# A change to a kernel

A Trainium2 kernel in raw Bass. Each change is traced through the code before it is run; then its result is given, and at the end why.

## The inputs

From the reference program:

~~~python
kernel_name = 'mk_early_fusion_embed_d2_tok_img768_r4_c01d93'
~~~

The reference program's inputs, by name, type and shape:

~~~text
x: float32 [16, 3, 112, 112]
x_txt: int32 [16, 77]
mask_BS_i1_0: int32 [16, 77]
L0_tok_W: float32 [192, 3840]
L0_tok_b: float32 [192]
L0_tok_gamma: float32 [192]
L0_tok_beta: float32 [192]
L0_txt_word_emb: float32 [30522, 192]
L0_txt_pos_emb: float32 [128, 192]
L0_txt_type_emb: float32 [2, 192]
L0_txt_ln_gamma: float32 [192]
L0_txt_ln_beta: float32 [192]
L0_attn_proj: float32 [64, 16]
L0_attn_ln1_g: float32 [192]
L0_attn_ln1_b: float32 [192]
L0_attn_ln2_g: float32 [192]
L0_attn_ln2_b: float32 [192]
L0_attn_W1: float32 [192, 768]
L0_attn_b1: float32 [768]
L0_attn_W2: float32 [768, 192]
L0_attn_b2: float32 [192]
L0_ffn_enc_w: float32 [192, 64]
L0_ffn_enc_b: float32 [64]
L0_ffn_sw_w: float32 [64, 8]
L0_ffn_sw_b: float32 [8]
L0_ffn_w1: float32 [8, 192, 64]
L0_ffn_b1: float32 [8, 64]
L0_ffn_w2: float32 [8, 64, 192]
L0_ffn_b2: float32 [8, 192]
L1_attn_W_q: float32 [192, 192]
L1_attn_W_k: float32 [192, 192]
L1_attn_W_v: float32 [192, 192]
L1_attn_W_o: float32 [192, 192]
L1_ffn_frac: float32 [2, 256]
L1_ffn_Wq: float32 [192, 192]
L1_ffn_bq: float32 [192]
L1_ffn_Wk: float32 [192, 192]
L1_ffn_bk: float32 [192]
L1_ffn_Wv: float32 [192, 192]
L1_ffn_bv: float32 [192]
L1_ffn_Wo: float32 [192, 192]
L1_ffn_bo: float32 [192]
L1_ffn_gamma: float32 []
L1_ffn_ln1_g: float32 [192]
L1_ffn_ln1_b: float32 [192]
L1_ffn_ln2_g: float32 [192]
L1_ffn_ln2_b: float32 [192]
L1_ffn_Wg: float32 [4, 192]
L1_ffn_bg: float32 [4]
L1_ffn_W1: float32 [4, 192, 768]
L1_ffn_b1: float32 [4, 768]
L1_ffn_W2: float32 [4, 768, 192]
L1_ffn_b2: float32 [4, 192]
~~~

## The kernel

This version passes the check below. Parts that the changes do not touch are left out, as marked.

~~~python
from contextlib import ExitStack
import concourse.bass as bass
from concourse import mybir
F32 = mybir.dt.float32
BF16 = mybir.dt.bfloat16
I32 = mybir.dt.int32
ALU = mybir.AluOpType
ACT = mybir.ActivationFunctionType
AX = mybir.AxisListType
B = 16
TI = 49
TT = 77
T = TI + TT
D = 192
KC = 96
NK = D // KC
HEADS = 12
HD = D // HEADS
HPC = KC // HD
PAD = 32
QB = 4
NQ = HEADS // QB
SB = NQ * T
VB = 5
LEAD = B + 2
FILL = -1
M = 64
F = 768
FC = F // 128
HK = 64
NH = D // HK
FP = FC // 2
G = 4
GT = G * T
NG = B // G
E0 = 8
R0 = 64
C0 = E0 * R0 // 128
E1 = 4
PF = 6
SHIFTS = 4
TA = 128
TB = D - TA
ONE = HD + 2
XP = 5
TQ = T + 1
(V_L1G, V_L1B, V_L2G, V_L2B, V_FB2, V_N1G, V_N1B, V_N2G, V_N2B) = range(9)
def program(nc, p1, tokw, tok_b, ids, types, word_emb, type_emb, rows_in, text_in, eps_in, vecs, favor_in, f_w1, f_b1, f_w2,
            enc_w, sw_w, x_w1, x_b1, x_w2, x_b2, a_w, g_w, gate_w, gate_bias, m_w1, m_b1, m_w2, m_b2, gamma,
            rope, ident_in, centre_in, same_in, causal_in, expand_in, iota_in, out):
    with ExitStack() as ctx:
        def sb(name, shape, dt=F32):
            return ctx.enter_context(nc.sbuf_tensor(name, shape, dt))
        def sem(name):
            return ctx.enter_context(nc.semaphore(name))
        bank = ctx.enter_context(nc.psum_tensor("bank", [128, 8, 512], F32))
        stream = sb("stream", [T, B, D])
        x1w = sb("x1", [T, B, D + 1])
        x1 = x1w[:, :, 0:D]
        vec = sb("vec", [T, 9, D])
        ident = sb("ident", [128, 128])
        identb = sb("identb", [128, 128], BF16)
        causal = sb("causal", [T, 3 * T], BF16)
        centre = sb("centre", [T, T])
        same = sb("same", [128, QB * HD])
        ropes = sb("ropes", [T, 2, D])
        iota8 = sb("iota8", [T, E0])
        expand = sb("expand", [E0, E0 * R0], BF16)
        ones = sb("ones", [HEADS, T])
        halves = sb("halves", [T, 2, B])
        xs = sb("xs", [T, G, D])
        xt = sb("xt", [KC + 1, 2, NK, T])
        ot = sb("ot", [KC + 1, 2, NK, T])
        fbuf = sb("fbuf", [128, 4 * F])
        xhid = fbuf[:, 0:C0 * GT].rearrange("p (f t) -> p f t", f=C0)
        xsn = fbuf[0:T, C0 * GT:C0 * GT + G * D].rearrange("p (t d) -> p t d", t=G)
        gamma_sb = sb("gamma_sb", [T, 1])
# ... lines 78 to 83 stand in the diff
        w_f2 = sb("w_f2", [128, FC, D])
        w_enc = sb("w_enc", [KC + 1, NK, R0])
        w_sw = sb("w_sw", [R0 + 1, E0])
        w_x1 = sb("w_x1", [KC, NK, E0 * R0])
        w_xb1 = sb("w_xb1", [128, C0])
        w_x2 = sb("w_x2", [128, C0, D])
        w_xb2 = sb("w_xb2", [E0, D])
        w_a = sb("w_a", [KC, NK, 4 * D])
        w_g = sb("w_g", [KC + 1, NK, 4 * D])
        w_gate = sb("w_gate", [128, NH, E1])
        gate_b = sb("gate_b", [T, E1])
        w_mb1 = sb("w_mb1", [128, E1, FC])
        w_mb2 = sb("w_mb2", [E1, D])
        w_m1 = sb("w_m1", [128, E1, NH, FP, 128])
        w_m2 = sb("w_m2", [128, E1, FC, D])
        work = sb("work", [128, PF * 5 * D])
        tokw_sb = work[:].rearrange("p (c s d) -> p c s d", c=PF, s=5)
        p1_all = sb("p1_sb", [128, 2 * PF * G * 64])
        grids = p1_all[:].rearrange("p (u c n y x) -> p u c n y x", u=2, c=PF, n=G, y=8)
        ids_sb = sb("ids_sb", [TT, B], I32)
        types_sb = sb("types_sb", [T, B], I32)
        typef = sb("typef", [T, B])
        tokb = sb("tokb", [128, 2])
        typerows = sb("typerows", [T, 2, D])
        rowtab = sb("rowtab", [T, 3, D])
        textrow = sb("textrow", [T, 1])
        epsrow = sb("epsrow", [T, 1])
        hid = work[:, 0:FC * GT].rearrange("p (f t) -> p f t", f=FC)
        acc = work[0:T, FC * GT:FC * GT + G * D].rearrange("p (t d) -> p t d", t=G)
        twice = work[0:T, FC * GT + G * D:FC * GT + 3 * G * D].rearrange("p (t c r d) -> p t c r d", t=G, c=NH, r=2)
        xt3 = sb("xt3", [128, NH, GT])
        st = sb("st", [T, B, 6])
        mean = sb("mean", [T, B])
        rstd = sb("rstd", [T, B])
        var = sb("var", [T, B])
        msum = sb("msum", [T, B])
        mdif = sb("mdif", [T, B])
        def statistics(name):
            return {part: sb(name + part, [T, B, 6] if part == "st" else [T, B])
                    for part in ("st", "mean", "var", "msum", "mdif", "rstd", "back")}
        raw = statistics("raw")
        emb = statistics("emb")
        mid = statistics("mid")
        rstd2 = sb("rstd2", [T, B])
        scale2 = sb("scale2", [T, B])
        back2 = sb("back2", [T, B])
        sq = sb("sq", [T, 2, D])
        ssum = sb("ssum", [T, 3, HEADS])
        mq = sb("mq", [T, HEADS])
        kmax = sb("kmax", [HEADS, 1])
        kdiag = sb("kdiag", [HEADS, HEADS])
        ek = fbuf[0:T, 0:2 * F].rearrange("p (u s m) -> p u s m", u=2, s=2)
        qp = fbuf[:, 2 * F:2 * F + 4 * NQ * TQ].rearrange("p (u s c n) -> p u s c n", u=2, s=2, c=NQ)
        xpad = sb("xpad", [T, XP, HEADS, PAD])
        xht = sb("xht", [128, SB])
        xsh = sb("xsh", [128, SB])
        cb = sb("cb", [128, HEADS // 2, 2 * PAD])
        osf = sb("osf", [128, SB])
        rden = sb("rden", [T, 2, HEADS])
        at = sb("at", [T, 2, D])
        pads = p1_all[0:T, 0:3 * 2 * HEADS * PAD].rearrange("p (u a h d) -> p u a h d", u=3, a=2, d=PAD)
        qpt = p1_all[:, 2304:2304 + SB]
        osb = p1_all[:, 2688:2688 + SB]
        prt = work[0:T, 0:2 * QB * SB].rearrange("p (u j n) -> p u j n", u=2, j=QB)
        qk2 = work[0:T, 3072:3072 + 2 * D]
        qkt = work[:, 3456:3456 + 3 * 2 * SB].rearrange("p (u a n) -> p u a n", u=3, a=2)
        vpad = sb("vpad", [T, VB, HEADS, PAD])
        seam = sb("seam", [128, 4 * NK * T])
        xtc = seam[0:KC + 1].rearrange("p (u a c t) -> p u a c t", u=2, a=2, c=NK)
        xtg = seam[0:KC + 1].rearrange("p (c t) -> p c t", c=NK)
        fx = seam[0:T, 0:2 * D].rearrange("p (u d) -> p u d", u=2)
        tokt = seam[:, 2 * D:2 * D + G * TI * 3 // 2]
        cbd = sb("cbd", [128, NQ, QB * HD])
        cq = sb("cq", [T, HEADS, HD])
        smax = sb("smax", [T, HEADS])
# ... lines 159 to 174 left out
        def S(name):
            if name not in sems:
                sems[name] = sem(name)
            return sems[name]
        early = [(ident[:], ident_in[0]), (w_f[:], favor_in), (rowtab[:], rows_in), (typerows[:], type_emb.partition_broadcast(T)),
# ... lines 180 to 218 left out
        def _(pool):
# ... lines 220 to 234 left out
            rs = [0]
            def inverse_deviation(P, n, lo=0):
                rs[0] += 1
                pool.wait_ge(S("var_ready"), rs[0])
                nc.gpsimd.tensor_tensor(rstd[0:P, lo:lo + n], var[0:P, lo:lo + n], halves[0:P, 0, 0:n], ALU.pow).then_inc(S("rstd_ready"), 1)
# ... lines 240 to 248 left out
            def causal_slot(s):
                if inside(s + 5):
                    attention_tokens("a", s + 5)
                if inside(s):
                    probs = prt[:, s % 2].rearrange("p j (c t) -> p (j c) t", t=T)
                    pool.wait_ge(S("a_p"), s + 1)
                    nc.gpsimd.affine_select(probs, probs, [[0, HEADS], [1, T]], ALU.is_ge, 0.0, base=0,
                                            channel_multiplier=-1).then_inc(S("a_sel"), 1)
            def standard_slot(s):
                if inside(s + 2):
                    pool.wait_ge(S("g_var"), s + 3)
                    nc.gpsimd.tensor_tensor(zstd[:], zvar[:], halves[:, 1, 0:HEADS], ALU.pow).then_inc(S("g_std"), 1)
                if inside(s + 5):
                    attention_tokens("g", s + 5)
            def power(x, source, dst, n, k, name):
                pool.wait_ge(S(name + "_var"), n + 1)
                nc.gpsimd.tensor_tensor(dst[:, G * k:G * k + G], source[:, G * k:G * k + G], halves[:, 0, 0:G], ALU.pow).then_inc(S(name + "_rstd"), 1)
            steps = [0]
            def raw_power(k):
                power(raw, raw["var"], raw["rstd"], k, k % NG, "raw")
            def emb_power(k):
                power(emb, emb["back"], emb["rstd"], 2 * k, k, "emb")
            def second_power(k):
                power(emb, back2, rstd2, 2 * k + 1, k, "emb")
            def mid_power(k):
                power(mid, mid["var"], mid["rstd"], k, k, "mid")
            def kernel_residual(k):
                pool.wait_ge(S("f_at"), k + 1)
                pool.wait_ge(S("f_x1"), k + 1)
                nc.gpsimd.tensor_tensor(x1[:, k, :], x1[:, k, :], at[:, 0, :], ALU.add).then_inc(S("f_x1sum"), 1)
                nc.gpsimd.tensor_tensor(stream[:, k, :], stream[:, k, :], vec[:, V_FB2, :], ALU.add).then_inc(S("pool_step"), 1)
                steps[0] += 1
                pool.wait_ge(S("f_x1sum"), k + 1)
                pool.wait_ge(S("pool_step"), steps[0])
                nc.gpsimd.tensor_tensor(stream[:, k, :], stream[:, k, :], x1[:, k, :], ALU.add).then_inc(S("f_sum"), 1)
            def kernel_tokens(k):
                x = fx[:, k % 2, :]
                pool.wait_ge(S("f_xs"), k + 1)
                nc.gpsimd.tensor_tensor(x, x, vec[:, V_L1G, :], ALU.mult).then_inc(S("pool_step"), 1)
                steps[0] += 1
                pool.wait_ge(S("pool_step"), steps[0])
                if inside(k - XP):
                    pool.wait_ge(S("f_ctx"), k - XP + 1)
                padded = xpad[:, k % XP, :, 0:HD]
                nc.gpsimd.tensor_tensor(padded, x.rearrange("p (h d) -> p h d", d=HD),
                                        vec[:, V_L1B, :].rearrange("p (h d) -> p h d", d=HD), ALU.add).then_inc(S("f_xp"), 1)
                pool.wait_ge(S("f_xp"), k + 1)
                if inside(k - 2):
                    pool.wait_ge(S("f_ss"), k - 1)
                nc.gpsimd.tensor_tensor(sq[:, k % 2, :].rearrange("p (h d) -> p h d", d=HD), padded, padded, ALU.mult).then_inc(S("f_sq"), 1)
            def features_floor(k):
                pool.wait_ge(S("f_ekexp"), k + 1)
                keys = ek[:, k % 2].rearrange("p s m -> p (s m)")
                nc.gpsimd.tensor_tensor(keys, keys, feps[0:T].to_broadcast([T, F]), ALU.add).then_inc(S("f_ek"), 1)
            def kernel_slot(s):
                if s % G == 1 and 0 < (s + 7) // G < NG:
                    raw_power((s + 7) // G)
                if s % G == 3 and 0 < (s + 5) // G < NG:
                    emb_power((s + 5) // G)
                if s % G == 2 and inside(s - 6):
                    mid_power((s - 6) // G)
                if inside(s - 1):
                    kernel_residual(s - 1)
                if s % G == 3 and 0 < (s + 5) // G < NG:
                    second_power((s + 5) // G)
                if inside(s + 1):
                    features_floor(s + 1)
                if inside(s + 4):
                    kernel_tokens(s + 4)
            raw_power(0)
            emb_power(0)
            second_power(0)
            pool.wait_ge(S("vec_in"), 16)
            for s in range(-4, B + 3):
                kernel_slot(s)
            pool.wait_ge(S("tok_mm"), NG)
            nc.gpsimd.memset(pads, 0.0).then_inc(S("pool_const"), 1)
            pool.wait_ge(S("pool_const"), 8)
            for u in range(3):
                nc.gpsimd.memset(pads[:, u, 1, :, HD:HD + 1], -1.0).then_inc(S("pool_const"), 1)
            for g in range(NG):
# ... lines 330 to 338 stand in the diff
                    pool.wait_ge(S("rstd_ready"), rs[0])
                causal_slot(s)
                if s >= G + 2 and (s - 2) % G == 0 and inside(s - G - 2):
                    inverse_deviation(T, G, s - G - 2)
                    pool.wait_ge(S("rstd_ready"), rs[0])
                standard_slot(s - LEAD)
            inverse_deviation(T, B)
            with pool.Fori(0, NG) as g:
                pool.wait_ge(S("m_var"), g + 1)
                nc.gpsimd.tensor_tensor(rstd[:, 0:G], var[:, 0:G], halves[:, 0, 0:G], ALU.pow).then_inc(S("m_rstd"), 1)
        @block.vector
        def _(dve):
            count = {"n": 0, "i": None, "per": 0, "c": 0}
            def enter(i, per):
                count.update(i=i, per=per, c=0)
            def leave(trips):
                assert count["c"] == count["per"], count
                count.update(n=count["n"] + trips * count["per"], i=None, c=0)
            def done(ins):
                ins.then_inc(S("dve_step"), 1)
                if count["i"] is None:
                    count["n"] += 1
                    dve.wait_ge(S("dve_step"), count["n"])
                else:
                    count["c"] += 1
                    dve.wait_ge(S("dve_step"), count["i"] * count["per"] + (count["n"] + count["c"]))
            stats = [0]
            norms = [0]
            def moments(P, n, eps, chain, lo=0):
                st_, mean_, var_, msum_, mdif_ = (x[0:P, lo:lo + n] for x in (st, mean, var, msum, mdif))
                nc.vector.tensor_tensor(msum_, st_[:, :, 1], st_[:, :, 4], ALU.add)
                nc.vector.tensor_tensor(mdif_, st_[:, :, 1], st_[:, :, 4], ALU.subtract)
                chain(nc.vector.tensor_tensor(var_, st_[:, :, 2], st_[:, :, 5], ALU.add))
                nc.vector.tensor_scalar(mean_, msum_, 0.5, None, ALU.mult)
                chain(nc.vector.scalar_tensor_tensor(mdif_, mdif_, 0.25, mdif_, ALU.mult, ALU.mult))
                chain(nc.vector.scalar_tensor_tensor(var_, var_, 1.0 / D, mdif_, ALU.mult, ALU.add))
                return nc.vector.tensor_scalar(var_, var_, eps, None, ALU.add)
            def count_row(P, src, b):
                nc.vector.bn_stats(st[0:P, b, :], src[0:P, b, :]).then_inc(S("stats"), 1)
            def count_rows(P, n, src, lo):
                for b in range(n):
                    count_row(P, src, lo + b)
                stats[0] += n
            def deviations(P, n, eps, lo=0):
                norms[0] += 1
                dve.wait_ge(S("stats"), stats[0])
                moments(P, n, eps, done, lo).then_inc(S("var_ready"), 1)
                return norms[0]
            def norm_stats(P, n, src, eps, lo=0):
                count_rows(P, n, src, lo)
                dve.wait_ge(S("rstd_ready"), deviations(P, n, eps, lo))
            def counted_norms():
                stats[0] += B
                dve.wait_ge(S("rstd_ready"), deviations(T, B, 1e-5))
            def normalise(dst, src, P, b):
                return nc.vector.tensor_scalar(dst, src, mean[0:P, bass.ts(b, 1)], rstd[0:P, bass.ts(b, 1)],
                                               ALU.subtract, ALU.mult)
            nc.vector.memset(xt[KC:KC + 1], 1.0).then_inc(S("dve_const"), 1)
            nc.vector.memset(ot[KC:KC + 1], 1.0).then_inc(S("dve_const"), 1)
            nc.vector.memset(enct[R0:R0 + 1], 1.0).then_inc(S("dve_const"), 1)
            nc.vector.memset(x1w[:, :, D:D + 1], 1.0).then_inc(S("dve_const"), 1)
            done(nc.vector.memset(vpad[:], 0.0))
            nc.vector.memset(vpad[:, :, :, HD:HD + 1], 1.0).then_inc(S("dve_const"), 1)
            nc.vector.memset(cb[:], 0.0).then_inc(S("dve_const"), 1)
            nc.vector.memset(onehot[:], 0.0).then_inc(S("dve_const"), 1)
            done(nc.vector.memset(stream[0:TI], 0.0))
            for shift, (c, lo, hi) in ((1, (0, 0, 128)), (1, (1, 0, 64)), (2, (1, 64, 128)), (2, (2, 0, 128)),
                                       (3, (3, 0, 128)), (3, (4, 0, 64)), (4, (4, 64, 128)), (4, (5, 0, 128))):
                dve.wait_ge(S(f"tok_in{c // 2}"), 32)
                w = tokw_sb[lo:hi, c, shift, :]
                nc.vector.tensor_tensor(w, w, tokw_sb[lo:hi, c, 0, :], ALU.add).then_inc(S("tokw_ready"), 1)
            dve.wait_ge(S("early_in"), 16 * len(early))
            nc.vector.tensor_scalar(w_f[:], w_f[:], HD ** -0.25, None, ALU.mult).then_inc(S("tokw_ready"), 1)
            nc.vector.tensor_copy(typef[:], types_sb[:])
            done(nc.vector.scalar_tensor_tensor(rowtab[:, 0, :], typerows[:, 0, :], textrow[:, 0:1], rowtab[:, 0, :], ALU.mult, ALU.add))
# ... lines 414 to 486 left out
            def key_max(k):
                dve.wait_ge(S("f_mqt"), k + 1)
                done(nc.vector.tensor_reduce(kmax[:], bank[0:HEADS, 0, 0:T], AX.X, ALU.max))
                nc.vector.tensor_scalar(kdiag[:], ident[0:HEADS, 0:HEADS], kmax[:], None, ALU.mult).then_inc(S("f_kd"), 1)
# ... lines 491 to 511 left out
            def gelu_normalise(g):
                dve.wait_ge(S("mid_rstd"), g + 1)
                if g > 0:
                    dve.wait_ge(S("n_xs"), 2 * g)
# ... lines 516 to 527 left out
            def doubled(shift, r):
                nc.vector.tensor_tensor(twice[:, :, :, r, :], xs[:].rearrange("p t (c d) -> p t c d", d=HK),
                                        vec[:, shift, :].rearrange("p (c d) -> p c d", d=HK).unsqueeze(1).to_broadcast([T, G, NH, HK]),
                                        ALU.add).then_inc(S("n_xs"), 1)
# ... lines 532 to 611 left out
            def doubled_tokens(g, scale, shift):
                dve.wait_ge(S("n_xs"), 2 * (NG + g))
# ... lines 614 to 649 left out
            def routed_sums(k):
                dve.wait_ge(S("x_y"), k + 1)
                for t in range(G):
                    b = G * k + t
                    nc.vector.scalar_tensor_tensor(stream[:, b, :], bank[0:T, out_bank(k, t), t % 2 * D:(t % 2 + 1) * D], pmax[:, t:t + 1],
                                                   stream[:, b, :], ALU.mult, ALU.add).then_inc(S("x_sum"), 1)
                dve.wait_ge(S("x_sum"), G * k + G)
# ... lines 657 to 731 left out
            def causal_slot(s):
                if inside(s + 1):
                    row_max("a", s + 1, 0)
                if inside(s - 2):
                    residual("a", s - 2)
                if inside(s + 1):
                    row_max("a", s + 1, 1)
                if inside(s - 1):
                    attended("a", s - 1)
                if inside(s + 3):
                    rotate(s + 3)
                if inside(s - 2):
                    count_attended("a", s - 2)
# ... lines 745 to 793 left out
            for s in range(FILL, B + 2 + LEAD):
                causal_slot(s)
# ... lines 796 to 855 left out
        def _(act):
# ... lines 857 to 886 left out
            def gelu_pair(g, p):
                act.wait_ge(S("n_hmm"), FP * g + p + 1)
                for h in range(2):
                    f = 2 * p + h
                    nc.scalar.activation(hid[:, f, :], bank[:, 2 + h, 0:GT], ACT.Gelu, bias=w_fb1[:, f:f + 1]).then_inc(S("n_hid"), 1)
# ... lines 892 to 939 left out
            def routed_hidden(k, c):
                act.wait_ge(S("x_hmm"), C0 * k + c + 1)
                nc.scalar.activation(xhid[:, c, :], bank[:, hidden_bank(k, c), 0:GT], ACT.Gelu, bias=w_xb1[:, c:c + 1]).then_inc(S("x_hid"), 1)
            def network_slot(s):
# ... lines 944 to 947 left out
                if s == NG:
                    causal_slot(-4)
                if s < NG:
                    gelu_pair(s, 1)
                if s > 0:
                    encoded(s - 1)
                if s == NG:
                    causal_slot(-3)
                if s < NG:
                    gelu_pair(s, 2)
                if s > 0:
                    route_exponentials(s - 1)
                if s == NG:
                    causal_slot(-2)
                if s > 0:
                    routed_hidden(s - 1, 0)
                if s + 1 < NG:
                    gelu_tokens(s + 1, 0)
                    gelu_tokens(s + 1, 1)
                if s > 0:
                    routed_hidden(s - 1, 1)
                    routed_hidden(s - 1, 2)
                if s + 1 < NG:
                    gelu_tokens(s + 1, 2)
                    gelu_tokens(s + 1, 3)
                if s > 0:
                    routed_hidden(s - 1, 3)
            def take_heads(n, k):
                act.wait_ge(S(n + "_qktmm"), k + 1)
                nc.scalar.copy(qkt[:, k % 3, 0, :], bank[:, 5, 0:SB])
                nc.scalar.copy(qkt[:, k % 3, 1, :], bank[:, 7, 0:SB]).then_inc(S(n + "_qkt"), 1)
            def take_output(n, k):
                act.wait_ge(S(n + "_pv"), k + 1)
                nc.scalar.copy(osb, bank[:, 6, 0:SB]).then_inc(S(n + "_osb"), 1)
            def exponentials(n, k):
                act.wait_ge(S(n + "_st"), k + 1)
                nc.scalar.activation(prt[:, k % 2], bank[0:T, 0:QB, 0:SB], ACT.Exp,
                                     scale=HD ** -0.5 if n == "a" else 1.0).then_inc(S(n + "_p"), 1)
            def take_shifted(n, k):
                act.wait_ge(S(n + "_qpmm"), k + 1)
                nc.scalar.copy(qpt, bank[:, 5, 0:SB]).then_inc(S(n + "_qpt"), 1)
            def take_attended(n, k):
                act.wait_ge(S(n + "_otmm"), k + 1)
                nc.scalar.copy(ot[0:KC, 0, :, :], bank[0:KC, 6, 0:NK * T].rearrange("p (c t) -> p c t", c=NK)).then_inc(S(n + "_ot"), 1)
            def causal_slot(s):
                if inside(s + 2):
                    take_heads("a", s + 2)
                if inside(s + 3):
                    act.wait_ge(S("a_vmm"), s + 4)
                    nc.scalar.copy(vpad[:, (s + 3) % VB, :, 0:HD], bank[0:T, 4, 256:256 + D].rearrange("p (h d) -> p h d", d=HD)).then_inc(S("a_v"), 1)
                if inside(s + 4):
                    act.wait_ge(S("a_xtmm"), s + 5)
                    nc.scalar.copy(xt[0:KC, s % 2, :, :], bank[0:KC, 4, 0:NK * T].rearrange("p (c t) -> p c t", c=NK)).then_inc(S("a_xt"), 1)
                if inside(s - 1):
                    take_output("a", s - 1)
                if inside(s):
                    exponentials("a", s)
                if inside(s + 1):
                    take_shifted("a", s + 1)
                if inside(s - 1):
                    take_attended("a", s - 1)
            def standard_slot(s):
                if inside(s + 2):
                    take_heads("g", s + 2)
                if inside(s - 1):
                    take_output("g", s - 1)
                if inside(s + 4):
                    act.wait_ge(S("g_xtmm"), s + 5)
                    nc.scalar.copy(xtc[:, s % 2].rearrange("p a c t -> p (a c t)"), bank[0:KC + 1, 4, 0:2 * NK * T]).then_inc(S("g_xt"), 1)
                if inside(s):
                    exponentials("g", s)
                if inside(s - 1):
                    take_attended("g", s - 1)
                if inside(s + 3):
                    act.wait_ge(S("g_qvmm"), s + 4)
                    nc.scalar.copy(pads[:, s % 3, 0, :, 0:HD], bank[0:T, 4, 0:D].rearrange("p (h d) -> p h d", d=HD)).then_inc(S("g_qv"), 1)
# ... lines 1024 to 1029 stand in the diff
            for s in range(FILL, B + 2 + LEAD):
                causal_slot(s)
                standard_slot(s - LEAD)
            def mixture_slot(g):
                for e in range(E1):
                    if e == 1:
                        act.wait_ge(S("m_lg"), g + 1)
                        nc.scalar.activation(lg[:, :, 0:E1], lg[:, :, 0:E1], ACT.Exp).then_inc(S("m_exp"), 1)
                    for f in range(FC):
                        pair = FP * (E1 * g + e) + f // 2
                        act.wait_ge(S("n_hmm"), FP * NG + pair + 1)
                        nc.scalar.activation(hid[:, f, :], bank[:, 2 + 4 * (pair % 2) + f % 2, 0:GT], ACT.Relu, bias=w_mb1[:, e, f:f + 1]).then_inc(S("n_hid"), 1)
                if g + 1 < NG:
                    doubled_tokens(g + 1)
            doubled_tokens(0)
            for g in range(NG):
                mixture_slot(g)
        @block.tensor
        def _(pe):
            mm = nc.tensor.matmul
            def image_product(k, w, grid, part, dy, dx, first, last):
                if part == 0:
                    return mm(bank[:, 5 if k == 1 else 4, 0:G * TI], w[:, 0:TA], grid[:, :, dy:dy + 7, dx:dx + 7], start=first, stop=last,
                              skip_group_check=True)
                for q in range(2):
                    ins = mm(bank[TB * q:TB * q + TB, 5 if k == 1 else 4, G * TI:G * TI * 3 // 2], w[:, TA:D],
                             grid[:, 2 * q:2 * q + 2, dy:dy + 7, dx:dx + 7], start=first, stop=last, skip_group_check=True)
                return ins
            def image_products(k, lo, hi):
                taps = ((1, 1), (1, 0), (0, 1), (0, 0))
                for n in range(lo, hi):
                    part, c, shift = n // (PF * SHIFTS), (n % (PF * SHIFTS)) // SHIFTS, n % SHIFTS
                    if n == 0:
                        if k > 1:
                            pe.wait_ge(S("tok_sb"), 2)
                        if k > 2:
                            pe.wait_ge(S("tok_in"), 2 * k)
                        pe.wait_ge(S("p1_in1" if k % 2 else "tok_in0"), 16 * ((k + 1) // 2) if k % 2 else 48)
                    dy, dx = taps[shift]
                    ins = image_product(k, tokw_sb[:, c, 1 + shift, :], grids[:, k % 2, c], part, dy, dx, n % (PF * SHIFTS) == 0,
                                        n % (PF * SHIFTS) == PF * SHIFTS - 1)
                if hi == 2 * PF * SHIFTS:
                    ins.then_inc(S("tok_mm"), 1)
            def first_image_products():
                taps = ((1, 1), (1, 0), (0, 1), (0, 0))
                for u in range(PF // 2):
                    pe.wait_ge(S(f"tok_in{u}"), 32)
                    pe.wait_ge(S("tokw_ready"), (3, 5, 8)[u])
                    for c in (2 * u, 2 * u + 1):
                        for part in range(2):
                            for shift in range(SHIFTS):
                                dy, dx = taps[shift]
                                ins = image_product(0, tokw_sb[:, c, 1 + shift, :], grids[:, 0, c], part, dy, dx, c == 0 and shift == 0 and part == 0,
                                                    c == PF - 1 and shift == SHIFTS - 1)
                ins.then_inc(S("tok_mm"), 1)
            def images_back(k, p):
                pe.wait_ge(S("tok_sb"), 2 * k + 2)
                if k > 0:
                    pe.wait_ge(S("tok_in"), 2 * k if k == 1 else 2 * k + p)
                back = bank[0:TI, 4 if k > 1 else 3 + 4 * p]
                for i in range(2):
                    n = 2 * p + i
                    nc.tensor.transpose(back[:, i * D:i * D + TA], tokt[:, n * TI:(n + 1) * TI], ident[:])
                    rows = slice(TB * p, TB * p + TB)
                    ins = nc.tensor.transpose(back[:, i * D + TA:(i + 1) * D], tokt[rows, (G + i) * TI:(G + i + 1) * TI], ident[rows, rows])
                ins.then_inc(S("tok_back"), 1)
            first_image_products()
            pe.wait_ge(S("early_in"), 16 * len(early))
            pe.wait_ge(S("dve_const"), 7)
            pe.wait_ge(S("pool_const"), 7)
            image_products(1, 0, 8)
            images_back(0, 0)
            images_back(0, 1)
            image_products(1, 8, 2 * PF * SHIFTS)
            image_products(2, 0, 8)
# ... lines 1105 to 1108 left out
            def key_transposes(k, name):
                for c in range(NQ):
                    ins = nc.tensor.transpose(bank[:, 0, c * T:(c + 1) * T],
                                              xpad[:, k % XP, QB * c:QB * c + QB, :].rearrange("p h d -> p (h d)"), ident[0:T, 0:T])
# ... lines 1113 to 1132 left out
            def kernel_slot(s):
# ... lines 1134 to 1138 left out
                if inside(s + 2):
                    pe.wait_ge(S("f_mq"), 2 * s + 6)
                    nc.tensor.transpose(bank[0:HEADS, 0, 0:T], mq[:], ident[0:T, 0:T]).then_inc(S("f_mqt"), 1)
# ... lines 1142 to 1188 left out
                if inside(s):
                    pe.wait_ge(S("f_osb"), s + 1)
                    for c in range(NQ):
                        ins = nc.tensor.transpose(bank[0:T, 7, c * 128:(c + 1) * 128], osf[:, c * T:(c + 1) * T], ident[:])
                    ins.then_inc(S("f_ob"), 1)
            def gelu_tokens(g, t):
                pe.wait_ge(S("n_xs"), 2 * g + 2)
# ... lines 1196 to 1199 left out
                for c in range(NH):
                    ins = nc.tensor.transpose(bank[:, t % 2 if g else 4, c * T:(c + 1) * T], twice[:, t, c, :, :].rearrange("p r d -> p (r d)"), ident[0:T, 0:T])
# ... lines 1202 to 1215 left out
            def gelu_outputs(g, pair):
                if g > 1:
                    pe.wait_ge(S("x_sum"), G * (g - 1))
# ... lines 1219 to 1226 left out
            def route_tokens(k):
                pe.wait_ge(S("x_xs"), k + 1)
                for c in range(NK):
                    for t in range(G):
                        ins = nc.tensor.transpose(bank[0:KC, c, t * T:(t + 1) * T], xsn[:, t, c * KC:(c + 1) * KC], ident[0:T, 0:T])
                ins.then_inc(S("x_xtmm"), 1)
            def doubled_tokens(g, ts):
                pe.wait_ge(S("n_xs"), 2 * (NG + g) + 2)
                for t in ts:
                    if t >= 2:
                        pe.wait_ge(S("n_xt"), B + G * g + t - 1)
                    for c in range(NH):
                        ins = nc.tensor.transpose(bank[:, t % 2, c * T:(c + 1) * T], twice[:, t, c, :, :].rearrange("p r d -> p (r d)"), ident[0:T, 0:T])
                    ins.then_inc(S("n_xtmm"), 1)
            def hidden_pair(w, p, pair):
                pe.wait_ge(S("n_hid"), FC * NG + 2 * max(pair - 1, 0))
                for c in range(NH):
                    for h in range(2):
                        rows = slice(HK * h, HK * h + HK)
                        ins = mm(bank[:, 2 + 4 * (pair % 2) + h, 0:GT], w[rows, c, p, :], xt3[rows, c, :], start=(c == 0), stop=(c == NH - 1))
                ins.then_inc(S("n_hmm"), 1)
            def outputs(w, t, chunks):
                for f in range(FC):
                    if t == 0:
                        pe.wait_ge(S("n_hid"), FC * NG + chunks + f + 1)
                    ins = mm(bank[0:T, 4 + t // 2, t % 2 * D:(t % 2 + 1) * D], hid[:, f, t * T:(t + 1) * T], w[:, f, :], start=(f == 0), stop=(f == FC - 1))
                ins.then_inc(S("n_y"), 1)
            def encode(k):
                pe.wait_ge(S("x_xt"), k + 1)
                pe.wait_ge(S("tail_ready"), 1)
                for c in range(NK):
                    kc = KC + (c == NK - 1)
                    ins = mm(bank[0:R0, 0, 0:GT], w_enc[0:kc, c, :], xtg[0:kc, c, :], start=(c == 0), stop=(c == NK - 1))
                ins.then_inc(S("x_encmm"), 1)
            def logits(k):
                pe.wait_ge(S("x_enc"), k + 1)
                for t in range(G):
                    ins = mm(bank[0:T, 1, t * E0:(t + 1) * E0], enct[:, t * T:(t + 1) * T], w_sw[:], start=True, stop=True)
                ins.then_inc(S("x_logits"), 1)
            def routes(k):
                pe.wait_ge(S("x_onehot"), k + 1)
                for t in range(G):
                    ins = nc.tensor.transpose(bank[0:E0, 0, t * T:(t + 1) * T], onehot[:, t, :], ident[0:T, 0:T])
                ins.then_inc(S("x_oht"), 1)
            def routed_hidden(k, c):
                if c == 0:
                    pe.wait_ge(S("f_at"), B)
                    pe.wait_ge(S("x_ohts"), k + 1)
                    if k == NG - 1:
                        pe.wait_ge(S("x_masked"), C0 * k)
                if c >= 2:
                    pe.wait_ge(S("x_hid"), C0 * k + c - 1)
                    pe.wait_ge(S("x_masked"), C0 * k + c - 1)
                for h in range(NK):
                    ins = mm(bank[:, hidden_bank(k, c), 0:GT], w_x1[:, h, c * 128:(c + 1) * 128], xtg[0:KC, h, :], start=(h == 0), stop=(h == NK - 1))
                ins.then_inc(S("x_hmm"), 1)
                if c < 2 and k + 1 < NG:
                    pe.wait_ge(S("n_hid"), FC * (k + 2))
                mm(bank[:, mask_bank(k, c), 0:GT], expand[:, c * 128:(c + 1) * 128], ohtb[:], start=True, stop=True).then_inc(S("x_mask"), 1)
            def routed_outputs(k):
                if k + 1 < NG:
                    pe.wait_ge(S("n_sum"), 2 * (k + 1) + 2)
                for t in range(G):
                    y = bank[0:T, out_bank(k, t), t % 2 * D:(t % 2 + 1) * D]
                    for c in range(C0):
                        if t == 0:
                            pe.wait_ge(S("x_masked"), C0 * k + c + 1)
                        mm(y, xhid[:, c, t * T:(t + 1) * T], w_x2[:, c, :], start=(c == 0), stop=False)
                    ins = mm(y, oht[:, t * T:(t + 1) * T], w_xb2[:], start=False, stop=True)
                ins.then_inc(S("x_y"), 1)
            def network_slot(s):
                if s < NG:
                    gelu_hidden(s, 0)
                if s > 0:
                    route_tokens(s - 1)
                if s < NG:
# ... lines 1303 to 1308 stand in the diff
                if s == NG:
                    causal_slot(-3)
                if s < NG:
                    gelu_hidden(s, 2)
                if s > 0:
                    logits(s - 1)
                if s == NG:
                    causal_slot(-2)
                if s < NG:
                    gelu_outputs(s, 0)
                if s > 0:
                    routes(s - 1)
                if s < NG:
                    gelu_outputs(s, 1)
                if s > 0:
                    routed_hidden(s - 1, 0)
                if s + 1 < NG:
                    gelu_tokens(s + 1, 0)
                    gelu_tokens(s + 1, 1)
                if s > 0:
                    routed_hidden(s - 1, 1)
                    routed_hidden(s - 1, 2)
                if s + 1 < NG:
                    gelu_tokens(s + 1, 2)
                    gelu_tokens(s + 1, 3)
                if s > 0:
                    routed_hidden(s - 1, 3)
                    routed_outputs(s - 1)
            def strip(j):
                return slice(PAD * j, PAD * j + HD)
            def strip1(j):
                return slice(PAD * j, PAD * j + HD + 1)
            def scores(n, k):
                pe.wait_ge(S(n + "_qkt"), k + 1)
                if inside(k - 2):
                    pe.wait_ge(S(n + "_p"), k - 1)
                if n == "a":
                    if k == 0:
                        pe.wait_ge(S("x_sum"), B)
                    for j in range(QB):
                        mm(bank[0:T, j, 0:SB], identb[0:T, 0:T], causal[:], start=True, stop=False, skip_group_check=True)
                for c in range(NQ):
                    cols = slice(c * T, c * T + T)
                    for j in range(QB):
                        ins = mm(bank[0:T, j, cols], qkt[strip(j), k % 3, 0, cols], qkt[strip(j), k % 3, 1, cols],
                                 start=(n == "g"), stop=True, skip_group_check=True)
                ins.then_inc(S(n + "_s"), 1)
            def shifted_scores(n, k):
                pe.wait_ge(S(n + "_qpt"), k + 1)
                if inside(k + 1):
                    pe.wait_ge(S(n + "_m"), 2 * k + 4)
                for c in range(NQ):
                    cols = slice(c * T, c * T + T)
                    for j in range(QB):
                        ins = mm(bank[0:T, j, cols], qkt[strip1(j), k % 3, 1, cols], qpt[strip1(j), cols], start=True, stop=True)
                ins.then_inc(S(n + "_st"), 1)
            def head_transposes(n, k):
                pe.wait_ge(S(n + ("_qk" if n == "a" else "_k")), k + 1)
                if n == "g":
                    pe.wait_ge(S("g_qv"), 2 * k + 1)
                    if inside(k - 1):
                        pe.wait_ge(S("g_prod"), k)
                if inside(k - 2):
                    pe.wait_ge(S(n + "_qpt"), k - 1)
                for a in range(2):
                    for c in range(NQ):
                        ins = nc.tensor.transpose(bank[:, 5 + 2 * a, c * T:(c + 1) * T],
                                                  pads[:, k % 3, a, QB * c:QB * c + QB, :].rearrange("p h d -> p (h d)"), ident[0:T, 0:T])
                ins.then_inc(S(n + "_qktmm"), 1)
            def shifted_queries(n, k):
                pe.wait_ge(S("a_m" if n == "a" else "g_q"), 2 * k + 2 if n == "a" else k + 1)
                if inside(k + 1):
                    pe.wait_ge(S(n + "_qkt"), k + 2)
                for c in range(NQ):
                    ins = nc.tensor.transpose(bank[:, 5, c * T:(c + 1) * T],
                                              pads[:, k % 3, 0, QB * c:QB * c + QB, :].rearrange("p h d -> p (h d)"), ident[0:T, 0:T])
# ... lines 1385 to 1397 left out
            def output_back(n, k):
                pe.wait_ge(S(n + "_osb"), k + 1)
                for c in range(NQ):
                    ins = nc.tensor.transpose(bank[0:T, 6, c * 128:(c + 1) * 128], osb[:, c * T:(c + 1) * T], ident[:])
                ins.then_inc(S(n + "_ob"), 1)
            def attended_transposes(n, k):
                pe.wait_ge(S(n + "_at"), k + 1)
                for c in range(NK):
                    ins = nc.tensor.transpose(bank[0:KC, 6, c * T:(c + 1) * T], at[:, 0, c * KC:(c + 1) * KC], ident[0:T, 0:T])
# ... lines 1407 to 1417 left out
            def causal_slot(s):
                if inside(s + 1):
                    scores("a", s + 1)
                if inside(s - 2):
                    output_projection("a", w_a, s - 2)
                if inside(s + 2):
                    head_transposes("a", s + 2)
                if inside(s + 4):
                    pe.wait_ge(S("a_xs"), s + 5)
                    if inside(s + 3):
                        pe.wait_ge(S("a_xt"), s + 4)
                    for c in range(NK):
                        ins = nc.tensor.transpose(bank[0:KC, 4, c * T:(c + 1) * T], xs[:, s % G, c * KC:(c + 1) * KC], ident[0:T, 0:T])
                    ins.then_inc(S("a_xtmm"), 1)
                if inside(s + 3):
                    pe.wait_ge(S("a_xt"), s + 4)
                    project(bank[0:T, 4, 256:256 + D], xt[:, (s + 3) % 2], w_a, KC, 2 * D, D).then_inc(S("a_vmm"), 1)
                if inside(s - 1):
                    values("a", s - 1)
                if inside(s):
                    shifted_scores("a", s)
                if inside(s - 1):
                    output_back("a", s - 1)
                if inside(s + 3):
                    pe.wait_ge(S("a_v"), s + 4)
                    if inside(s + 4):
                        pe.wait_ge(S("a_xt"), s + 5)
                    project(bank[0:T, 4, 0:2 * D], xt[:, (s + 3) % 2], w_a, KC, 0, 2 * D).then_inc(S("a_qkmm"), 1)
                if inside(s + 1):
                    shifted_queries("a", s + 1)
                if inside(s - 1):
                    attended_transposes("a", s - 1)
# ... lines 1450 to 1464 left out
            def centred_tokens(k):
# ... lines 1466 to 1471 left out
                for c in range(NK):
                    nc.tensor.transpose(bank[0:rows, 4, c * T:(c + 1) * T], x1w[:, k, c * KC:c * KC + rows], ident[0:T, 0:T])
# ... lines 1474 to 1514 left out
            for s in range(FILL, B + 2 + LEAD):
                causal_slot(s)
                standard_slot(s - LEAD)
            def mixture_slot(g):
# ... lines 1519 to 1527 left out
                for e in range(E1):
                    for p in range(FP):
                        if e == 1 and p == FP - 1:
                            pe.wait_ge(S("m_comb"), g + 1)
                            for t in range(G):
                                ins = nc.tensor.transpose(bank[0:E1, 0, t * T:(t + 1) * T], pe_[:, t, E1:2 * E1], ident[0:T, 0:T])
# ... lines 1534 to 1636 left out
~~~

## The check

Each version is built for the chip and then run in the instruction-level simulator with its race detector on. The run must end, and the outputs must be finite and agree with the reference within bounds. A version can fail by a data race, a semaphore race, a deadlock, NaN or inf, wrong values, a read of memory that it has not written, or a refusal by the build. The simulator fills memory that was never written with NaN and refuses most reads of bytes that still belong to an earlier tile.

## Change 1, to the kernel above

~~~diff
--- before.py
+++ after.py
@@ -78,6 +78,7 @@
         gsign = sb("gsign", [T, 1])
         gabs = sb("gabs", [T, 1])
         gneg = sb("gneg", [T, 1])
+        spare = sb("spare", [1, 1])
         w_f = sb("w_f", [128, 3, 2 * M])
         w_f1 = sb("w_f1", [128, NH, FP, 128])
         w_fb1 = sb("w_fb1", [128, FC])
@@ -330,9 +331,12 @@
                 raw_power(NG + g)
                 if g > 0:
                     inverse_deviation(T, G, G * (g - 1))
+                if g == 2:
+                    pool.wait_ge(S("n_xs"), 2 * NG)
+                    pool.wait_ge(S("rstd_ready"), rs[0])
+                    for s in range(-5, FILL):
+                        causal_slot(s)
             pool.wait_ge(S("rstd_ready"), rs[0])
-            for s in range(-5, FILL):
-                causal_slot(s)
             for s in range(FILL, B + 2 + LEAD):
                 if s == G - 1:
                     inverse_deviation(T, G, B - G)
@@ -1024,6 +1028,7 @@
                     nc.scalar.copy(vpad[:, (s + 4) % VB, :, 0:HD], bank[0:T, 4, D:2 * D].rearrange("p (h d) -> p h d", d=HD)).then_inc(S("g_qv"), 1)
                 if inside(s + 1):
                     take_shifted("g", s + 1)
+            nc.scalar.activation(spare[:], ident[0:1, 0:1], ACT.Gelu)
             act.wait_ge(S("weights_in"), 16 * NW)
             for s in range(NG + 1):
                 network_slot(s)
@@ -1303,6 +1308,7 @@
                     gelu_hidden(s, 1)
                 if s == NG:
                     pe.wait_ge(S("pool_const"), 11)
+                    pe.wait_ge(S("x_sum"), G * (NG - 1))
                     causal_slot(-4)
                 if s > 0:
                     encode(s - 1)
~~~

### Trace

1. Hunks in order.
 - Allocation: `spare`, SBUF [1, 1] F32.
 - Pool: `causal_slot(s)` for s = -5..-2 moves from after the `for g in range(NG)` loop into its g == 2 trip, behind waits on `n_xs` (8) and `rstd_ready`. It touches `xs`, `a_xs`, `mean`, `rstd` and `stream`.
 - ACT: one Gelu from `ident[0:1, 0:1]` into `spare`, ahead of the `weights_in` wait.
 - PE: at s == NG, a wait `x_sum >= G * (NG - 1)` = 12 before `causal_slot(-4)`, which writes bank 4.

2. Does `spare` fit and is it legal? The growth is 4 bytes per partition before padding. Lines 159 to 174 hold further allocations, so the exact total cannot be formed. ScalarE may read and write SBUF, and fp32 is aligned. Nothing reads `spare`, so its value reaches no output.

3. Is `ident` loaded before ACT reads it? It is the first entry of `early`. PE waits `early_in` for the full count before its transposes against `ident`, and ACT consumes PE results in the earlier phases. ACT's early lines (857 to 886) are left out, but the network phase needs the token and kernel phases done first. No printed line writes `ident` again. A Gelu uses the same function as `gelu_pair`, and its neighbours share no operand with it.

4. Which tokens move? With s = -5, -4, -3, -2, `inside(s + 5)` gives k = 0, 1, 2, 3, and `inside(s)` is false, so no `affine_select` moves. The body of `attention_tokens` is left out; PE's read `xs[:, s % G, ...]` after `a_xs` shows slots 0 to 3 of `xs` as its product.

5. Is `xs` still in use when Pool overwrites it? DVE `doubled` reads all of `xs` and increments `n_xs`. PE's `n_xs >= 2 * g + 2` makes two increments per group, so 8 covers both reads of group 3, the last of the network phase. `wait_ge(S("n_xs"), 2 * NG)` is exactly 8. The mixture's later increments start above 8 and require the attention phases to finish. The routed path reads `xsn`, which lies in `fbuf`. The old reader is closed.

6. Are the statistics of samples 0 to 3 ready? At g = 1 Pool runs `inverse_deviation(T, G, 0)`, at g = 2 `inverse_deviation(T, G, 4)`. Each waits `var_ready`, and `mean_` is issued before chained DVE steps that precede that increment. The new `rstd_ready` wait at `rs[0]` = 2 covers Pool's own writes. Later trips touch samples 8 onward. `stream[:, 0:4]` is final after routed group 0.

7. Can Pool stall at g = 2? Value 8 needs group 3's `gelu_normalise`, which waits `mid_rstd >= 4`; `mid_power(3)` ran at kernel slot 18. PE performs `gelu_tokens(3, ...)` in slot 2, behind `n_xs >= 8`, before `routed_outputs(2)` in slot 3. Both things Pool does at g = 3, `raw_power(7)` and the deviation of group 2, come downstream of that. Thus `n_xs` 8 does not require Pool's g = 3 trip.

8. What did the late `a_xs` protect? Formerly `a_xs` followed `inverse_deviation(T, G, 8)`, so routed sums of group 2 were done before PE wrote bank 4. Now `a_xs` can arrive sooner. The new `x_sum >= 12` restores this: each group adds four, and DVE waits and adds in group order.

9. Former `a_xs` also followed `raw_power(7)`, meaning gelu group 3 was summed out of PSUM. Is that lost? `routed_outputs(2)` has `k + 1 < NG`, so it waits `n_sum >= 2 * 3 + 2` = 8 before `x_y`, and `x_sum` 12 follows `x_y`. The output banks of gelu group 3 are therefore evacuated. The same function waits `x_masked` for all four chunks, up to 12, so routed hidden and mask banks of group 2 are consumed too.

10. Can the PE wait deadlock? The old Pool path already required `x_sum` 12 before the first `a_xs`, and PE blocked on `a_xs` at this very place. The new wait demands nothing later.

11. Slots -3 and -2 write banks 4, 5 and 7 and feed `xt`, `vpad`, `pads` and `qkt`. All sit behind PE's new wait. `qkt` overlaps `twice`, last read by PE's group 3 tokens in slot 2; `hid` was read before `n_sum` 8. The `pads` memsets remain behind `pool_const` 11. Slot 4's interleaving with encode, logits and routes is unchanged.

12. No fault is found. The riskiest access is PE's first write to bank 4 after the earlier `a_xs`; `x_sum >= 12`, with `n_sum >= 8` behind it, closes it. The omitted body of `attention_tokens` is the residual doubt. A pass is forecast.

Verdict before the run: it passes the check (chance of passing: 86 in 100).

### Result

The version passed the check. It also gave the right result on a Trainium2 chip.

## Why change 1 passed

A near version failed with a data race:

~~~text
PsumBankConflict: PSUM bank conflict (core 0): DVE READ(bank) and the earlier PE WRITE(bank) both use PSUM bank 4, partitions 0-31, and nothing orders them: the earlier instruction is PE instruction #1352 and engine DVE is only synchronized with PE instructions through #1342.
Prior Instruction I-6143 :  PE Matmult out=[dt.float32@bank_set+2174:[[4096, 96], [1, 126]]] in=[dt.float32@ident_set:[[128, 126], [1, 126]], dt.float32@xs_set+96:[[768, 126], [1, 96]]] start_tensor_calc=True stop_tensor_calc=True is_transpose=True tile_size=(128, 128) tile_position=(0, 0)  update:S[a_xtmm]++1
[cut]
~~~

From that version to this one:

~~~diff
--- before.py
+++ after.py
@@ -1309,4 +1309,5 @@
                 if s == NG:
                     pe.wait_ge(S("pool_const"), 11)
+                    pe.wait_ge(S("x_sum"), G * (NG - 1))
                     causal_slot(-4)
                 if s > 0:
~~~

The risk is that Pool now runs `causal_slot(s)` for s = -5..-2 in the `g == 2` trip, so `a_xs` can arrive before routed group 2 is finished. Before the change, Pool first went through its g = 3 trip, with `inverse_deviation(T, G, 8)`, and that held PE back indirectly.

At s == NG, PE runs `causal_slot(-4)`, whose transposes write `bank[0:KC, 4, ...]`. The near version lacks only `pe.wait_ge(S("x_sum"), G * (NG - 1))`. Its message names a PE transpose from `xs_set+96` with update `a_xtmm`, the second 96-column chunk of slot 0. A DVE read of bank 4 was synchronized with PE only through #1342, while the write is #1352. The DVE instruction is not named; likely it is a read of `out_bank(k, t)` in `routed_sums(2)`.

The added wait needs 12. `routed_sums` adds G = 4 per group, so 12 arrives only after the third group's reads of PSUM. The rule, from the message and the PSUM page, is that accesses by two engines to one bank and quadrant must be ordered. The older data in `xs` is protected separately by `pool.wait_ge(S("n_xs"), 2 * NG)`, which is 8.

The trace in hindsight. The forecast was right. Step 8 decided it: it saw that the early `a_xs` drops an indirect order and that `x_sum >= 12` restores it for bank 4, the bank in the near version's message. Step 11 names `twice` and `hid` but leaves out that `qkt`, from column 3456, also overlaps `acc`, columns 3024 to 3792. Steps 4, 6 and 8 lean on left-out lines: the body of `attention_tokens`, and where DVE calls `deviations` for each group. Step 8 leans also on `out_bank`, which is not printed. The passing run settles, for the simulator, the doubt over `attention_tokens` and the deadlock question of steps 7 and 10; the chip run separately gave the right result.

To carry over. When a producer's signal is moved earlier, list what its old position ordered indirectly, PSUM bank reads by a third engine included, and check that a wait with the right count, new or already there, covers each directly or through what lies behind it.
